# A change to a kernel

A Trainium2 kernel in Tile for eight cores. Each change is traced through the code before it is run; then its result is given, and at the end why.

## The inputs

From the reference program:

~~~python
kernel_name = 'mk_sandwich_d2_jaxref_r8_82e15a'
~~~

The reference program's inputs, by name, type and shape, before any split over the cores:

~~~text
L0_attn_x: bfloat16 [4, 1024, 128]
L0_attn_Wq: bfloat16 [128, 128]
L0_attn_Wk: bfloat16 [128, 128]
L0_attn_Wv: bfloat16 [128, 128]
L0_attn_Wo: bfloat16 [128, 128]
L0_ffn_centroids: bfloat16 [8, 128]
L0_ffn_ln_g: bfloat16 [8, 128]
L0_ffn_ln_b: bfloat16 [8, 128]
L0_ffn_w1: bfloat16 [8, 512, 128]
L0_ffn_b1: bfloat16 [8, 512]
L0_ffn_w2: bfloat16 [8, 128, 512]
L0_ffn_b2: bfloat16 [8, 128]
L1_attn_W_qkv: bfloat16 [128, 384]
L1_attn_b_qkv: bfloat16 [384]
L1_attn_W_proj: bfloat16 [128, 128]
L1_attn_b_proj: bfloat16 [128]
L1_ffn_ln_scale: bfloat16 [128]
L1_ffn_ln_bias: bfloat16 [128]
L1_ffn_attn_w: bfloat16 [128, 128]
L1_ffn_attn_b: bfloat16 [128]
L1_ffn_gate_w: bfloat16 [8, 128]
L1_ffn_w1: bfloat16 [8, 128, 512]
L1_ffn_b1: bfloat16 [8, 512]
L1_ffn_w2: bfloat16 [8, 512, 128]
L1_ffn_b2: bfloat16 [8, 128]
L1_ffn_next_w: bfloat16 [128, 128]
L1_ffn_next_b: bfloat16 [128]
~~~

## The kernel

This version passes the check below.

~~~python
import numpy as np
from concourse import mybir
import concourse.bass as bass
from concourse.replica_groups import get_hbm_peer
A = mybir.ActivationFunctionType
OP = mybir.AluOpType
F16 = mybir.dt.float16
F32 = mybir.dt.float32
BF = mybir.dt.bfloat16
EPS = 1e-5
SC = 8 ** -0.5
T_A = float(np.log(0.85 / 0.15))
T_B = float(np.log(0.95 / 0.05))
T_C = float(np.log(0.25 / 0.75))
T_D = float(np.log(0.1 / 0.9))
def input_shard_spec():
    return {
        "L0_attn_x": (("core_a", "core_b"), None, None),
        "L1_ffn_w1": ("core_b", None, None),
        "L1_ffn_b1": ("core_b", None),
        "L1_ffn_w2": ("core_b", None, None),
        "L1_ffn_b2": ("core_b", None),
    }
def _tables():
    import ml_dtypes
    inv = (1.0 / 10000.0 ** (np.arange(0, 8, 2, dtype=np.float32) / 8)).astype(np.float32)
    f = np.outer(np.arange(1024, dtype=np.float32), inv)
    e = np.concatenate([f, f], -1)
    cs = np.stack([np.tile(np.cos(e).T, (16, 1)), np.tile(np.sin(e).T, (16, 1))], 1)
    cs = cs.reshape(128, 2, 4, 256).transpose(0, 2, 1, 3).astype(np.float16)
    p = np.arange(128)
    ident = np.eye(128, dtype=np.float32)
    rot = np.zeros((128, 128), np.float32)
    for c in range(64):
        rot[2 * c + 1, 2 * c] = -1.0
        rot[2 * c, 2 * c + 1] = 1.0
    k = p[:, None]
    q = np.arange(64)[None]
    neg = np.concatenate([np.where(k <= 2 * q + par, 0.0, -1e30) for par in range(2)], 1)
    maskc = ((p[:, None] % 32) // 8 == np.arange(4)[None]).astype(np.float32)
    b16 = np.concatenate([ident, rot, neg, maskc], 1).astype(ml_dtypes.bfloat16)
    delta = np.zeros((4, 4, 128), np.float16)
    for r in range(4):
        delta[r, r] = 1
    return np.ascontiguousarray(cs), b16, delta.reshape(4, 512)
def kernel(tc, ins, outs):
    nc = tc.nc
    out = outs[0]
    cs_np, b16_np, delta_np = _tables()
    cs_d = nc.inline_tensor(cs_np, name="cs_tab")
    b16_d = nc.inline_tensor(b16_np, name="b16_tab")
    dl_d = nc.inline_tensor(delta_np, name="dl_tab")
    with tc.sbuf_pool(name="cst", bufs=1) as cp, tc.sbuf_pool(name="wk", bufs=3) as wp, \
         tc.psum_pool(name="ps", bufs=1) as pp:
        body(tc, nc, ins, out, cs_d, b16_d, dl_d, cp, wp, pp)
def body(tc, nc, ins, out, cs_d, b16_d, dl_d, cp, wp, pp):
    V, S, G, T = nc.vector, nc.scalar, nc.gpsimd, nc.tensor
    x_d = ins["L0_attn_x"][0]
    def ct(shape, dt, name):
        return cp.tile(shape, dt, name=name)
    def pst(shape, dt=F32, tag="m", bufs=3):
        return pp.tile(shape, dt, name="ps_" + tag, tag=tag, bufs=bufs)
    def wt(shape, dt, name, bufs=3):
        return wp.tile(shape, dt, name=name, tag=name, bufs=bufs)
    x_sb = ct([128, 4, 2, 128], BF, "x_sb")
    xk = x_d.rearrange("(g p q) d -> p g q d", p=128, q=2)
    wn = ct([128, 4, 128], BF, "wn")
    b16 = ct([128, 388], BF, "b16")
    ident = ct([128, 128], F16, "ident")
    cs = ct([128, 4, 2, 256], F16, "cs")
    nc.sync.dma_start(x_sb[:, 0], xk[:, 0])
    nc.scalar.dma_start(b16[:], b16_d[:])
    nc.sync.dma_start(wn[:, 0], ins["L0_attn_Wk"][:])
    nc.scalar.dma_start(wn[:, 1], ins["L0_attn_Wq"][:])
    nc.sync.dma_start(cs[:, 0], cs_d[:, 0])
    nc.scalar.dma_start(wn[:, 2], ins["L0_attn_Wv"][:])
    nc.sync.dma_start(x_sb[:, 1:4], xk[:, 1:4])
    nc.sync.dma_start(wn[:, 3], ins["L0_attn_Wo"][:])
    nc.sync.dma_start(cs[:, 1:4], cs_d[:, 1:4])
    pid = nc.partition_id()
    par = pid % 2
    identb = b16[:, 0:128]
    rows = ct([128, 128], BF, "rows")
    V.memset(rows[:], 0.0)
    def row(r, ap):
        n = ap.shape[0]
        nc.sync.dma_start(rows[r:r + n, :], ap)
    w1T = ct([128, 8, 512], BF, "w1T")
    w2T = ct([128, 4, 8, 128], BF, "w2T")
    row(0, ins["L0_ffn_centroids"][:])
    row(8, ins["L0_ffn_ln_g"][:])
    row(16, ins["L0_ffn_ln_b"][:])
    nc.sync.dma_start_transpose(w1T[:].rearrange("p e f -> p (e f)"), ins["L0_ffn_w1"][:].flatten_outer_dims())
    w2f = ins["L0_ffn_w2"][:].flatten_outer_dims()
    for t in range(4):
        nc.sync.dma_start_transpose(w2T[:, t].rearrange("p e d -> p (e d)"), w2f[:, 128 * t:128 * t + 128])
    b1n = ct([8, 512], BF, "b1n")
    nc.sync.dma_start(b1n[:], ins["L0_ffn_b1"][:])
    b2p = ct([16, 128], BF, "b2p")
    V.memset(b2p[:], 0.0)
    nc.sync.dma_start(b2p[8:16, :], ins["L0_ffn_b2"][:])
    row(56, ins["L1_attn_b_qkv"].rearrange("(a d) -> a d", d=128))
    row(59, ins["L1_ffn_ln_scale"].rearrange("(a d) -> a d", a=1))
    row(60, ins["L1_ffn_ln_bias"].rearrange("(a d) -> a d", a=1))
    row(61, ins["L1_ffn_attn_b"].rearrange("(a d) -> a d", a=1))
    row(62, ins["L1_ffn_b2"][:])
    brow = ct([1, 256], BF, "brow")
    nc.sync.dma_start(brow[:, 0:128], ins["L1_ffn_next_b"].rearrange("(a d) -> a d", a=1))
    nc.sync.dma_start(brow[:, 128:256], ins["L1_attn_b_proj"].rearrange("(a d) -> a d", a=1))
    b1L1 = ct([4, 4, 128], BF, "b1L1")
    nc.sync.dma_start(b1L1[:], ins["L1_ffn_b1"].rearrange("e (t f) -> t e f", f=128))
    delta4 = ct([4, 512], F16, "delta4")
    nc.sync.dma_start(delta4[:], dl_d[:])
    wqkv = ct([128, 384], BF, "wqkv")
    nc.sync.dma_start(wqkv[:], ins["L1_attn_W_qkv"][:])
    wproj = ct([128, 128], BF, "wproj")
    nc.sync.dma_start(wproj[:], ins["L1_attn_W_proj"][:])
    awT = ct([128, 2, 128], BF, "awT")
    nc.sync.dma_start_transpose(awT[:, 0], ins["L1_ffn_attn_w"][:])
    nc.sync.dma_start_transpose(awT[:, 1], ins["L1_ffn_next_w"][:])
    w1b = ct([128, 4, 512], BF, "w1b")
    nc.sync.dma_start(w1b[:], ins["L1_ffn_w1"].rearrange("e d f -> d e f"))
    w2b = ct([128, 4, 4, 128], BF, "w2b")
    nc.sync.dma_start(w2b[:], ins["L1_ffn_w2"].rearrange("e (t f) d -> f e t d", f=128))
    ET = mybir.EngineType
    with tc.manual_schedule(engines={ET.PE, ET.Activation, ET.DVE, ET.Pool}):
        compute(**{k: v for k, v in locals().items() if k not in ("k",)})
def compute(tc, nc, out, cp, wp, pp, V, S, G, T, ct, pst, wt, x_sb, wn, b16, ident, identb, cs, par, rows, w1T, w2T, b1n, b2p,
            brow, b1L1, delta4, wqkv, wproj, awT, w1b, w2b, **_):
    pw = ct([128, 16], F32, "pw")
    V.memset(pw[:], -0.5)
    V.memset(pw[:, 10:11], 0.5)
    warm = ct([128, 1], F32, "warm")
    S.activation(warm[:], pw[:, 0:1], A.Exp)
    ones = ct([128, 128], F16, "ones")
    V.memset(ones[:], 1.0)
    zer = ct([128, 264], F16, "zer")
    V.memset(zer[:], 0.0)
    mv = ct([128, 8, 2], F32, "mv")
    rs = ct([128, 8], F32, "rs")
    xnT = ct([128, 1024], F16, "xnT")
    kT = ct([128, 1024], F16, "kT")
    qc = ct([128, 4, 4, 128], F16, "qc")
    va = ct([128, 8, 16, 9], F16, "va")
    lnbM = ct([128, 136], BF, "lnbM")
    b1p = ct([16, 4, 128], F16, "b1p")
    v3 = ct([128, 8, 129], F16, "v3")
    G.memset(va[:, :, :, 8:9], 1.0)
    G.memset(lnbM[:], 0.0)
    G.memset(b1p[:], 0.0)
    G.memset(v3[:, :, 128:129], 1.0)
    def stats(mv, src):
        st = wt([128, 6], F32, "bnst", 6)
        V.bn_stats(st[:], src)
        V.bn_aggr(mv, st[:])
    wqk = ct([128, 2, 256], BF, "wqk")
    wvo = ct([128, 2, 128], BF, "wvo")
    mk = ct([128, 4], F32, "mk")
    cmn = ct([128, 64], BF, "cmn")
    def prep_stats(ks):
        for k in ks:
            stats(mv[:, k], x_sb[:, k // 2, k % 2])
        n = len(ks)
        ve = wt([128, 8], F32, "ve")
        V.tensor_scalar(ve[:, 0:n], mv[:, ks[0]:ks[0] + n, 1], EPS, None, OP.add)
        G.tensor_tensor(rs[:, ks[0]:ks[0] + n], ve[:, 0:n], pw[:, 0:n], OP.pow)
    def prep(g):
        first = g == 0
        C = S.copy if first else V.tensor_copy
        tp = pst([128, 2, 128], F16)
        for k in (2 * g, 2 * g + 1):
            xn = wt([128, 128], F16, "xn")
            V.tensor_scalar(xn[:], x_sb[:, g, k % 2], mv[:, k, 0:1], rs[:, k:k + 1], OP.subtract, OP.mult)
            T.transpose(tp[:, k % 2], xn[:], ident[:])
        yield
        gs = slice(256 * g, 256 * g + 256)
        C(xnT[:, gs].rearrange("p (k q) -> p q k", q=2), tp[:])
        yield
        kp = pst([128, 2, 256])
        T.matmul(kp[:, 0], lhsT=wqk[:, 0, 0:128], rhs=xnT[:, gs], start=True, stop=True)
        T.matmul(kp[:, 1], lhsT=wqk[:, 0, 128:256], rhs=xnT[:, gs], start=True, stop=True)
        yield
        t2 = wt([128, 2, 256], F16, "t2")
        V.tensor_tensor(t2[:], kp[:], cs[:, g], OP.mult)
        E = V if first else G
        E.tensor_tensor(kT[:, gs], t2[:, 0], t2[:, 1], OP.add)
        own = xnT[:, gs].rearrange("p (k q) -> p q k", q=2)[:, bass.ds(par, 1), :].rearrange("p o k -> p (o k)")
        qp = pst([128, 2, 128])
        T.matmul(qp[:, 0], lhsT=wqk[:, 1, 0:128], rhs=own, start=True, stop=True)
        T.matmul(qp[:, 1], lhsT=wqk[:, 1, 128:256], rhs=own, start=True, stop=True)
        yield
        t3 = wt([128, 2, 128], F16, "t3")
        csv = cs[:, g].rearrange("p i (k q) -> p i q k", q=2)[:, :, bass.ds(par, 1), :].rearrange("p i o k -> p i (o k)")
        V.tensor_tensor(t3[:], qp[:], csv, OP.mult)
        qr = wt([128, 128], F16, "qr")
        E.tensor_tensor(qr[:], t3[:, 0], t3[:, 1], OP.add)
        vp = pst([128, 2, 128])
        for k in range(2):
            T.matmul(vp[:, k], lhsT=xnT[:, 256 * g + 128 * k:256 * g + 128 * k + 128], rhs=wvo[:, 0], start=True, stop=True)
        if not first:
            yield
        for c in range(4):
            V.tensor_scalar(qc[:, g, c], qr[:], mk[:, c:c + 1], None, OP.mult)
        C(va[:, 2 * g:2 * g + 2, :, 0:8], vp[:].rearrange("p k (h d) -> p k h d", d=8))
        yield
    x1 = ct([128, 4, 128], F32, "x1")
    otile = {}
    last_pv = {}
    def units(g):
        kbs = [2 * g, 2 * g + 1] + list(range(2 * g))
        return [(g, kb, hf, i == len(kbs) - 1 and hf == 1) for i, kb in enumerate(kbs) for hf in range(2)]
    def scores(u):
        g, kb, hf, _ = u
        n = 64 if kb == 2 * g + 1 else 128
        st = pst([128, 2, 512], tag="st", bufs=2)
        diag = kb >= 2 * g
        for jj in range(2):
            j = 2 * hf + jj
            T.matmul(st[:, jj, 0:4 * n], lhsT=kT[32 * j:32 * j + 32, 128 * kb:128 * kb + 128],
                     rhs=qc[32 * j:32 * j + 32, g, :, 128 - n:128], start=True, stop=not diag)
        if diag:
            for jj in range(2):
                T.matmul(st[:, jj, 0:4 * n].rearrange("p (c q) -> p c q", c=4)[:, :, 0:64], lhsT=identb,
                         rhs=cmn[:].unsqueeze(1).to_broadcast([128, 4, 64]), start=False, stop=True)
        return st
    def expo(u, st):
        g, kb, hf, _ = u
        n = 64 if kb == 2 * g + 1 else 128
        pt = wt([128, 2, 512], BF, "pt", 4)
        S.activation(pt[:, :, 0:4 * n], st[:, :, 0:4 * n], A.Exp, scale=SC)
        return pt
    def pvmm(u, pt):
        g, kb, hf, last = u
        n = 64 if kb == 2 * g + 1 else 128
        if g not in otile:
            otile[g] = pst([128, 16, 9], tag="o", bufs=1)
            T.matmul(otile[g][:].rearrange("p h d -> p (h d)"), lhsT=zer[:, 0:128], rhs=zer[:, 0:144], start=True, stop=False, skip_group_check=True)
        o = otile[g]
        for c in range(4):
            for jj in range(2):
                h = 4 * (2 * hf + jj) + c
                T.matmul(o[128 - n:128, h, :], lhsT=pt[:, jj, n * c:n * c + n], rhs=va[:, kb, h, :],
                         start=False, stop=(last and c == 3 and jj == 1), skip_group_check=True)
    def rstd(src, tagm, n=1):
        m = wt([128, 2], F32, tagm + "m")
        stats(m[:], src)
        e = wt([128, 2], F32, tagm + "e")
        V.tensor_scalar(e[:, 0:1], m[:, 1:2], EPS, None, OP.add)
        G.tensor_tensor(e[:, 1:2], e[:, 0:1], pw[:, 0:1], OP.pow)
        return m, e
    cT = ct([128, 128], F32, "cT")
    cT16 = ct([128, 16], F16, "cT16")
    w1g = ct([128, 8, 512], F16, "w1g")
    def prep2():
        tp = pst([128, 128], BF)
        T.transpose(tp[:], rows[:], identb)
        yield
        V.tensor_copy(cT[:], tp[:])
        V.tensor_copy(cT16[:, 0:8], cT[:, 0:8])
        V.tensor_copy(lnbM[:, 0:136:17], cT[:, 16:24])
        yield
        for e in range(8):
            V.tensor_scalar(w1g[:, e], w1T[:, e], cT[:, 8 + e:9 + e], None, OP.mult)
            if e % 2:
                yield
        bp = pst([16, 512])
        for e in range(8):
            T.matmul(bp[:], lhsT=lnbM[:, 16 * e:16 * e + 16], rhs=w1T[:, e], start=(e == 0), stop=(e == 7))
        yield
        V.tensor_tensor(b1p[0:8].rearrange("p t f -> p (t f)"), bp[0:8], b1n[:], OP.add)
        yield
    x2 = ct([128, 4, 128], F32, "x2")
    x3T = ct([128, 512], F16, "x3T")
    def stage2(g):
        tail = g == 3
        C = S.copy if tail else V.tensor_copy
        o = otile[g]
        rc = wt([128, 16], F32, "rc")
        V.reciprocal(rc[:], o[:, :, 8])
        on = wt([128, 16, 8], F16, "on")
        V.tensor_tensor(on[:], o[:, :, 0:8], rc[:].unsqueeze(2).to_broadcast([128, 16, 8]), OP.mult)
        yield
        tp = pst([128, 128], F16)
        T.transpose(tp[:], on[:].rearrange("p h d -> p (h d)"), ident[:])
        yield
        oT = wt([128, 128], F16, "oT")
        C(oT[:], tp[:])
        yield
        ao = pst([128, 128])
        T.matmul(ao[:], lhsT=oT[:], rhs=wvo[:, 1], start=True, stop=True)
        yield
        m, e = rstd(ao[:], "l1")
        yield
        t = wt([128, 128], F32, "lat")
        V.tensor_scalar(t[:], ao[:], m[:, 0:1], e[:, 1:2], OP.subtract, OP.mult)
        V.tensor_tensor(x1[:, g], t[:], x_sb[:, g, bass.ds(par, 1)].rearrange("p o d -> p (o d)"), OP.add)
        m = wt([128, 2], F32, "l2m")
        stats(m[:], x1[:, g])
        e2 = wt([128, 3], F32, "l2e")
        V.tensor_scalar(e2[:, 0:1], m[:, 1:2], EPS, None, OP.add)
        V.tensor_scalar(e2[:, 1:3], m[:, 1:2].to_broadcast([128, 2]), 1.0 + EPS, EPS * EPS, OP.mult, OP.add)
        r = wt([128, 3], F32, "l2r")
        G.tensor_tensor(r[:], e2[:], pw[:, 8:11], OP.pow)
        yield
        z = wt([128, 128], F16, "z")
        V.tensor_scalar(z[:], x1[:, g], m[:, 0:1], r[:, 1:2], OP.subtract, OP.mult)
        rho = wt([128, 1], F32, "rho")
        V.tensor_tensor(rho[:], r[:, 0:1], r[:, 2:3], OP.mult)
        yield
        tp = pst([128, 128], F16)
        T.transpose(tp[:], z[:], ident[:])
        xs = wt([128, 128], F16, "xs")
        G.tensor_scalar(xs[:], z[:], rho[:, 0:1], None, OP.mult)
        yield
        zT = wt([128, 128], F16, "zT")
        C(zT[:], tp[:])
        yield
        af = pst([128, 8])
        T.matmul(af[:], lhsT=zT[:], rhs=cT16[:, 0:8], start=True, stop=True)
        yield
        mx = wt([128, 4], F32, "mx")
        V.reduce_max(mx[:, 0:1], af[:], axis=mybir.AxisListType.X)
        w16 = wt([128, 16], F16, "w16")
        V.tensor_scalar(w16[:, 0:8], af[:], mx[:, 0:1], None, OP.is_equal)
        V.tensor_tensor(mx[:, 1:2], mx[:, 0:1], rho[:, 0:1], OP.mult)
        yield
        zTe = wt([128, 8, 128], F16, "zTe", 2)
        for i in range(2):
            M = pst([128, 4, 128])
            for e in range(4):
                T.matmul(M[:, e], lhsT=w16[:, 4 * i + e:4 * i + e + 1].to_broadcast([128, 128]), rhs=ident[:], start=True, stop=True)
            if i == 0:
                S.activation(mx[:, 2:3], mx[:, 1:2], A.Exp, scale=-1.0)
            yield
            V.tensor_tensor(zTe[:, 4 * i:4 * i + 4], M[:], zT[:].unsqueeze(1).to_broadcast([128, 4, 128]), OP.mult)
            if i == 0:
                V.tensor_scalar(mx[:, 3:4], mx[:, 2:3], 1.0, None, OP.add)
                V.reciprocal(mx[:, 2:3], mx[:, 3:4])
                V.tensor_scalar(w16[:, 8:16], w16[:, 0:8], mx[:, 2:3], None, OP.mult)
        w32 = wt([128, 8], F32, "w32")
        V.tensor_scalar(w32[:], w16[:, 0:8], mx[:, 2:3], None, OP.mult)
        tp2 = pst([16, 128], F16)
        T.transpose(tp2[:], w16[:], ident[:])
        yield
        ohT = wt([16, 128], F16, "ohT")
        C(ohT[:], tp2[:])
        h = pst([128, 4, 128])
        hs = wt([128, 4, 128], F16, "hs", 2)
        for t in range(4):
            for e in range(8):
                T.matmul(h[:, t], lhsT=w1g[:, e, 128 * t:128 * t + 128], rhs=zTe[:, e], start=(e == 0), stop=False)
            if t % 2 == 0 and not tail:
                T.matmul(h[:, t], lhsT=b1p[:, t], rhs=ohT[:], start=False, stop=True)
                yield
            else:
                T.matmul(h[:, t], lhsT=b1p[:, t], rhs=ohT[:], start=False, stop=True)
        yield
        if tail:
            V.tensor_scalar(hs[:, 0:2], h[:, 0:2], 0.0, None, OP.max)
            S.activation(hs[:, 2:4], h[:, 2:4], A.Relu)
        else:
            V.tensor_scalar(hs[:], h[:], 0.0, None, OP.max)
        yield
        ys = wt([128, 8, 128], F16, "ys", 2)
        yy = []
        for i in range(2):
            y = pst([128, 4, 128])
            for t in range(4):
                T.matmul(y[:].rearrange("p e d -> p (e d)"), lhsT=hs[:, t], rhs=w2T[:, t, 4 * i:4 * i + 4].rearrange("p e d -> p (e d)"), start=(t == 0), stop=(t == 3))
            if tail and i == 0:
                for e in range(4):
                    S.activation(ys[:, e], y[:, e], A.Copy, scale=w32[:, e:e + 1])
            else:
                yield
                V.tensor_tensor(ys[:, 4 * i:4 * i + 4], y[:], w32[:, 4 * i:4 * i + 4].unsqueeze(2).to_broadcast([128, 4, 128]), OP.mult)
        yield
        os_ = pst([128, 128])
        T.matmul(os_[:], lhsT=ident[:], rhs=xs[:], start=True, stop=False)
        T.matmul(os_[:], lhsT=ohT[:], rhs=b2p[:], start=False, stop=False)
        for e in range(8):
            T.matmul(os_[:], lhsT=ident[:], rhs=ys[:, e], start=False, stop=(e == 7))
        yield
        m, e = rstd(os_[:], "l3")
        yield
        t = wt([128, 128], F32, "lat")
        V.tensor_scalar(t[:], os_[:], m[:, 0:1], e[:, 1:2], OP.subtract, OP.mult)
        V.tensor_tensor(x2[:, g], t[:], x1[:, g], OP.add)
        m, e = rstd(x2[:, g], "l4")
        yield
        xn3 = wt([128, 128], F16, "xn3")
        V.tensor_scalar(xn3[:], x2[:, g], m[:, 0:1], e[:, 1:2], OP.subtract, OP.mult)
        yield
        tp = pst([128, 128], F16)
        T.transpose(tp[:], xn3[:], ident[:])
        yield
        C(x3T[:, 128 * g:128 * g + 128], tp[:])
        yield
    x3oA = ct([128, 384], F16, "x3oA")
    x3oB = ct([128, 128], F16, "x3oB")
    def exchange(cols, dst, stream):
        with tc.collective(replica_groups=[list(range(8))], shared_outs=[dst[:]], sems=1, stream=stream) as cc:
            for arm in tc.SwitchCoreId([mybir.EngineType.Pool], n=128):
                peer = get_hbm_peer(arm.pa)
                cc.remote_dma(dst[:], x3T[:, cols], remote_sem=cc.sems[0], pid=peer.peer_pid,
                              routing_id=peer.peer_routing_id, dma_engine_mask=peer.peer_dma_mask)
            yield
            cc.wait_inc(cc.sems[0], 16, acquire=[dst[:]])
    wvp = ct([128, 128], F16, "wvp")
    prb = ct([128, 128], F32, "prb")
    awg = ct([128, 128], F16, "awg")
    ab = ct([128, 1], F32, "ab")
    nrow = ct([1, 4, 128], F16, "nrow")
    def consts():
        wvT = ct([128, 128], BF, "wvT")
        tpv = pst([128, 128], BF)
        T.transpose(tpv[:], wqkv[:, 256:384], identb)
        yield
        V.tensor_copy(wvT[:], tpv[:])
        b16T = ct([128, 6], BF, "b16T")
        V.tensor_copy(b16T[:, 0:1], cT[:, 58:59])
        V.tensor_copy(b16T[:, 1:2], cT[:, 60:61])
        V.tensor_copy(b16T[:, 2:6], cT[:, 62:66])
        V.tensor_scalar(awg[:], awT[:, 0], cT[:, 59:60], None, OP.mult)
        yield
        pv = pst([128, 128])
        T.matmul(pv[:], lhsT=wvT[:], rhs=wproj[:], start=True, stop=True)
        yield
        V.tensor_copy(wvp[:], pv[:])
        pb = pst([1, 128])
        T.matmul(pb[:], lhsT=b16T[:, 0:1], rhs=wproj[:], start=True, stop=True)
        yield
        prow = ct([1, 128], F16, "prow")
        V.tensor_tensor(prow[:], pb[:], brow[:, 128:256], OP.add)
        yield
        pb2 = pst([128, 128])
        T.matmul(pb2[:], lhsT=ones[0:1, :], rhs=prow[:], start=True, stop=True)
        yield
        V.tensor_copy(prb[:], pb2[:])
        ap_ = pst([128, 1])
        T.matmul(ap_[:], lhsT=awT[:, 0], rhs=b16T[:, 1:2], start=True, stop=True)
        yield
        V.tensor_tensor(ab[:], ap_[:], cT[:, 61:62], OP.add)
        nb = pst([1, 4, 128])
        for g in range(4):
            T.matmul(nb[:, g], lhsT=b16T[:, 2 + g:3 + g], rhs=awT[:, 1], start=True, stop=True)
        yield
        V.tensor_tensor(nrow[:], nb[:], brow[:, 0:128].unsqueeze(1).to_broadcast([1, 4, 128]), OP.add)
        yield
    q3 = ct([128, 512], F16, "q3")
    k3 = ct([128, 8, 128], F16, "k3")
    pj = []
    npv = [0, 0]
    def s3q(c0, n):
        qp = pst([128, 512])
        T.matmul(qp[:, 0:n], lhsT=wqkv[:, 0:128], rhs=x3T[:, c0:c0 + n], start=True, stop=True)
        yield
        S.activation(q3[:, c0:c0 + n], qp[:, 0:n], A.Identity, bias=cT[:, 56:57])
    def s3kv(src, b0, n):
        kp = pst([128, 512])
        T.matmul(kp[:, 0:n], lhsT=wqkv[:, 128:256], rhs=src, start=True, stop=True)
        yield
        S.activation(k3[:, b0:b0 + n // 128].rearrange("p b k -> p (b k)"), kp[:, 0:n], A.Identity, bias=cT[:, 57:58])
        vp = pst([128, 4, 128])
        for k in range(n // 128):
            T.matmul(vp[:, k], lhsT=src[:, 128 * k:128 * k + 128], rhs=wvp[:], start=True, stop=True)
        yield
        V.tensor_copy(v3[:, b0:b0 + n // 128, 0:128], vp[:, 0:n // 128])
    def unit(nb_, w, segs):
        st = pst([128, 2, 512], tag="st", bufs=2)
        flat = st[:].rearrange("p a b -> p (a b)")
        vw = flat[:, 0:w] if nb_ == 1 else st[:, :, 0:w]
        for (b, c, kb, q0, qn) in segs:
            T.matmul(st[:, b, c:c + qn], lhsT=k3[:, kb], rhs=q3[:, q0:q0 + qn], start=True, stop=True)
        W = nb_ * w
        def tl(name, dt=F16):
            t = wt([128, 1024], dt, name, 2)
            return t[:, 0:W], (t[:, 0:W] if nb_ == 1 else t[:, 0:W].rearrange("p (a b) -> p a b", a=nb_))
        s16, s16v = tl("s16")
        S.activation(s16v, vw, A.Copy, scale=SC)
        yield
        ms = []
        for i, (thr, op, lo) in enumerate(((T_C, OP.is_ge, 0.3), (T_D, OP.is_ge, 1.0 / 3.0), (T_A, OP.is_gt, 2.0 / 3.0), (T_B, OP.is_gt, 0.75))):
            mm, _ = tl(f"mm{i}")
            V.tensor_scalar(mm, s16, thr, lo, op, OP.max)
            ms.append(mm)
            if i == 1:
                V.tensor_tensor(ms[0], ms[0], ms[1], OP.mult)
        V.tensor_tensor(ms[2], ms[2], ms[3], OP.mult)
        yield
        V.tensor_tensor(ms[0], ms[0], ms[2], OP.mult)
        V.tensor_tensor(s16, ms[0], s16, OP.mult)
        p3, _ = tl("p3", BF)
        S.activation(p3, s16, A.Exp, scale=2.0)
        yield
        for (b, c, kb, q0, qn) in segs:
            off = b * w + c if nb_ > 1 else b * 512 + c
            for i in range(qn // 128):
                g = q0 // 128 + i
                npv[g // 2] += 1
                T.matmul(pj[g // 2][:, g % 2], lhsT=p3[:, off + 128 * i:off + 128 * i + 128], rhs=v3[:, kb],
                         start=False, stop=(npv[g // 2] == 16), skip_group_check=True)
        yield
    x3 = ct([128, 4, 128], F32, "x3")
    fins = {}
    def lnstat2(src):
        m = wt([128, 2, 2], F32, "s4m")
        for i in range(2):
            stats(m[:, i], src[:, i])
        return m
    def rstd2(src):
        m = lnstat2(src)
        e = wt([128, 2, 2], F32, "s4f")
        V.tensor_scalar(e[:, 0], m[:, :, 1], EPS, None, OP.add)
        G.tensor_tensor(e[:, 1], e[:, 0], pw[:, 0:2], OP.pow)
        return m, e
    def norm_add2(dst, src, res, m, e):
        t = wt([128, 2, 128], F32, "s4t")
        for i in range(2):
            V.tensor_scalar(t[:, i], src[:, i], m[:, i, 0:1], e[:, 1, i:i + 1], OP.subtract, OP.mult)
        V.tensor_tensor(dst, t[:], res, OP.add)
    def stage4(hf):
        g0 = 2 * hf
        rden = wt([128, 2], F32, "rden")
        V.reciprocal(rden[:], pj[hf][:, :, 128])
        u = wt([128, 2, 128], F32, "u4")
        for i in range(2):
            V.scalar_tensor_tensor(u[:, i], pj[hf][:, i, 0:128], rden[:, i:i + 1], prb[:], OP.mult, OP.add)
        m, e = rstd2(u)
        yield
        xx = x3[:, g0:g0 + 2]
        norm_add2(xx, u, x2[:, g0:g0 + 2], m, e)
        m = lnstat2(xx)
        e = wt([128, 4], F32, "s4e")
        V.tensor_scalar(e[:, 0:2], m[:, :, 1], EPS, None, OP.add)
        V.tensor_scalar(e[:, 2:4], m[:, :, 1], 1.0 + EPS, EPS * EPS, OP.mult, OP.add)
        r = wt([128, 4], F32, "s4r")
        G.tensor_tensor(r[:], e[:], pw[:, 0:4], OP.pow)
        yield
        z = wt([128, 2, 128], F16, "z4")
        fl = wt([128, 2, 128], F16, "fl4")
        tp = pst([128, 2, 128], F16)
        for i in range(2):
            V.tensor_scalar(z[:, i], xx[:, i], m[:, i, 0:1], r[:, 2 + i:3 + i], OP.subtract, OP.mult)
            T.transpose(tp[:, i], z[:, i], ident[:])
        for i in range(2):
            V.tensor_scalar(fl[:, i], xx[:, i], m[:, i, 0:1], r[:, i:i + 1], OP.subtract, OP.mult)
        yield
        zT = wt([128, 2, 128], F16, "zT4")
        S.copy(zT[:], tp[:])
        yield
        xa = pst([128, 2, 128])
        for i in range(2):
            T.matmul(xa[:, i], lhsT=fl[:, i], rhs=ident[:], start=True, stop=False)
            T.matmul(xa[:, i], lhsT=awg[:], rhs=zT[:, i], start=False, stop=True)
        yield
        xaT = wt([128, 2, 128], F16, "xaT4")
        V.tensor_scalar(xaT[:], xa[:], ab[:, 0:1], None, OP.add)
        yield
        hss = []
        for i in range(2):
            g = g0 + i
            h = pst([128, 2, 512], tag="st", bufs=2)
            T.matmul(h[:, 0], lhsT=b1L1[:, g], rhs=delta4[:], start=True, stop=False)
            for t in range(4):
                T.matmul(h[:, 0, 128 * t:128 * t + 128], lhsT=w1b[:, g, 128 * t:128 * t + 128], rhs=xaT[:, i], start=False, stop=(t == 3))
            hs = wt([128, 4, 128], F16, "hs4", 4)
            S.activation(hs[:].rearrange("p t q -> p (t q)"), h[:, 0], A.Gelu)
            hss.append(hs)
        yield
        eo = pst([128, 2, 128])
        for i in range(2):
            g = g0 + i
            for t in range(4):
                T.matmul(eo[:, i], lhsT=w2b[:, g, t], rhs=hss[i][:, t], start=(t == 0), stop=(t == 3))
        yield
        eoT = wt([128, 2, 128], F16, "eoT")
        V.tensor_copy(eoT[:], eo[:])
        yield
        no = pst([128, 2, 128])
        for i in range(2):
            T.matmul(no[:, i], lhsT=ones[0:1, :], rhs=nrow[:, g0 + i], start=True, stop=False)
            T.matmul(no[:, i], lhsT=eoT[:, i], rhs=awT[:, 1], start=False, stop=True)
        gl = wt([128, 2, 128], F32, "gl4")
        S.activation(gl[:], no[:], A.Gelu)
        yield
        m, e = rstd2(gl)
        yield
        fin = ct([128, 2, 128], BF, f"fin{hf}")
        norm_add2(fin[:], gl, xx, m, e)
        fins[hf] = fin
        yield
    def drain(gen):
        for _ in gen:
            pass
    def step(active, n=1):
        for _ in range(n):
            for gen in list(active):
                try:
                    next(gen)
                except StopIteration:
                    active.remove(gen)
    V.tensor_copy(ident[:], identb)
    V.tensor_copy(mk[:], b16[:, 384:388])
    prep_stats([0, 1])
    wps = pst([128, 2, 256])
    for a in range(2):
        T.matmul(wps[:, a], lhsT=wn[:, a], rhs=b16[:, 0:256], start=True, stop=True)
    S.copy(wqk[:], wps[:])
    V.tensor_copy(cmn[:], b16[:, 256:384].rearrange("p (q i) -> p q i", q=2)[:, bass.ds(par, 1), :].rearrange("p o i -> p (o i)"))
    def wtrans(a):
        wps2 = pst([128, 128], BF)
        T.transpose(wps2[:], wn[:, 2 + a], identb)
        (V.tensor_copy if a else S.copy)(wvo[:, a], wps2[:])
    p0 = prep(0)
    next(p0)
    wtrans(0)
    drain(p0)
    prep_stats([2, 3])
    gens = {g: prep(g) for g in (1, 2, 3)}
    us = [u for g in range(4) for u in units(g)]
    st = scores(us[0])
    active = [gens[1]]
    s2 = {}
    for i, u in enumerate(us):
        g = u[0]
        pt = expo(u, st)
        if i + 1 < len(us):
            ng = us[i + 1][0]
            if ng in gens and ng != g:
                drain(gens.pop(ng))
            st = scores(us[i + 1])
        step(active)
        pvmm(u, pt)
        if u[3]:
            s2[g] = stage2(g)
            if g == 3:
                break
            active.append(s2[g])
            if g == 0:
                wtrans(1)
                active.append(prep2())
                prep_stats([4, 5, 6, 7])
                active.insert(0, gens[2])
            if g == 1:
                active.insert(0, gens[3])
                active.append(consts())
        step(active)
    step(active, 99)
    drain(s2[3])
    for c0, dst, nm in ((slice(0, 384), x3oA, "pairA"), (slice(384, 512), x3oB, "pairB")):
        drain(exchange(c0, dst, nm))
    drain(s3q(0, 512))
    drain(s3kv(x3T[:], 0, 512))
    drain(s3kv(x3oA[:], 4, 384))
    drain(s3kv(x3oB[:], 7, 128))
    for i in range(2):
        pj.append(pst([128, 2, 129], tag="o", bufs=1) if i == 0 else pst([128, 2, 129]))
        T.matmul(pj[i][:].rearrange("p g d -> p (g d)"), lhsT=zer[:, 0:128], rhs=zer[:, 0:258], start=True, stop=False, skip_group_check=True)
    us3 = [unit(2, 512, [(0, 0, 2 * u, 0, 512), (1, 0, 2 * u + 1, 0, 512)]) for u in range(4)]
    act3 = []
    for u in us3:
        act3.append(u)
        step(act3, 2)
    step(act3, 9)
    h4 = [stage4(0), stage4(1)]
    step(h4, 20)
    ov = out.rearrange("c (g p q) d -> g p c (q d)", g=4, q=2)
    for g in range(4):
        every = ct([128, 8, 128], BF, f"every{g}")
        with tc.collective(replica_groups=[list(range(8))], shared_outs=[every[:]], sems=1, stream=f"out{g}") as cc:
            inc = cc.remote_dma_broadcast_einops(every[:], fins[g // 2][:, g % 2], remote_sem=cc.sems[0], repeat="R p f -> S p R f")
            cc.wait_inc(cc.sems[0], inc, acquire=[every[:]])
        [nc.sync, nc.scalar][g % 2].dma_start(ov[g], every[:].rearrange("p (c q) d -> p c (q d)", q=2))
~~~

## The check

Each version is built for the chip and then run in the instruction-level simulator with its race detector on. The run must end, and the outputs must be finite and agree with the reference within bounds. A version can fail by a data race, a semaphore race, a deadlock, NaN or inf, wrong values, a read of memory that it has not written, or a refusal by the build. The simulator fills memory that was never written with NaN and refuses most reads of bytes that still belong to an earlier tile. Tile gives a tile its slot at its first write; tiles of one tag take their slots in the order in which the code first writes them, while other ready work may be reordered; a deadlock over slots is found when the kernel is built. The race detector takes semaphore waits and drains, with what follows from them, as order. Queue order serves between TensorE's matmuls and transposes, except in the row-tile case below; on another engine it does not order a compute instruction's write after an earlier compute instruction's read, whatever the distance. It also counts as data races, when nothing orders them, two engines on one PSUM bank and 32-partition quadrant, reads included; two matmuls from different row tiles of one tiling mode into one bank and quadrant; and two Pool instructions in which different Q7 cores both read or both write the same 16 partitions, the cores being counted from each operand's start partition. A wait on an engine's compute instruction covers its earlier compute instructions. Most reads of SBUF or PSUM bytes last written under another tensor's name are refused, padding included.

## Change 1, to the kernel above

~~~diff
--- before.py
+++ after.py
@@ -167,42 +167,50 @@
     def prep(g):
         first = g == 0
         C = S.copy if first else V.tensor_copy
-        tp = pst([128, 2, 128], F16)
+        xns = []
         for k in (2 * g, 2 * g + 1):
             xn = wt([128, 128], F16, "xn")
             V.tensor_scalar(xn[:], x_sb[:, g, k % 2], mv[:, k, 0:1], rs[:, k:k + 1], OP.subtract, OP.mult)
-            T.transpose(tp[:, k % 2], xn[:], ident[:])
-        yield
+            xns.append(xn)
+        yield 0.8
+        tp = pst([128, 2, 128], F16)
+        for k in range(2):
+            T.transpose(tp[:, k], xns[k][:], ident[:])
+        yield 0.5
         gs = slice(256 * g, 256 * g + 256)
         C(xnT[:, gs].rearrange("p (k q) -> p q k", q=2), tp[:])
-        yield
-        kp = pst([128, 2, 256])
-        T.matmul(kp[:, 0], lhsT=wqk[:, 0, 0:128], rhs=xnT[:, gs], start=True, stop=True)
-        T.matmul(kp[:, 1], lhsT=wqk[:, 0, 128:256], rhs=xnT[:, gs], start=True, stop=True)
-        yield
-        t2 = wt([128, 2, 256], F16, "t2")
-        V.tensor_tensor(t2[:], kp[:], cs[:, g], OP.mult)
-        E = V if first else G
-        E.tensor_tensor(kT[:, gs], t2[:, 0], t2[:, 1], OP.add)
+        yield 0.6
         own = xnT[:, gs].rearrange("p (k q) -> p q k", q=2)[:, bass.ds(par, 1), :].rearrange("p o k -> p (o k)")
         qp = pst([128, 2, 128])
         T.matmul(qp[:, 0], lhsT=wqk[:, 1, 0:128], rhs=own, start=True, stop=True)
         T.matmul(qp[:, 1], lhsT=wqk[:, 1, 128:256], rhs=own, start=True, stop=True)
-        yield
+        kp = pst([128, 2, 256])
+        T.matmul(kp[:, 0], lhsT=wqk[:, 0, 0:128], rhs=xnT[:, gs], start=True, stop=True)
+        T.matmul(kp[:, 1], lhsT=wqk[:, 0, 128:256], rhs=xnT[:, gs], start=True, stop=True)
+        yield 0.8
         t3 = wt([128, 2, 128], F16, "t3")
         csv = cs[:, g].rearrange("p i (k q) -> p i q k", q=2)[:, :, bass.ds(par, 1), :].rearrange("p i o k -> p i (o k)")
         V.tensor_tensor(t3[:], qp[:], csv, OP.mult)
+        E = V if first else G
+        t2 = wt([128, 2, 256], F16, "t2")
         qr = wt([128, 128], F16, "qr")
+        V.tensor_tensor(t2[:], kp[:], cs[:, g], OP.mult)
         E.tensor_tensor(qr[:], t3[:, 0], t3[:, 1], OP.add)
+        E.tensor_tensor(kT[:, gs], t2[:, 0], t2[:, 1], OP.add)
         vp = pst([128, 2, 128])
         for k in range(2):
             T.matmul(vp[:, k], lhsT=xnT[:, 256 * g + 128 * k:256 * g + 128 * k + 128], rhs=wvo[:, 0], start=True, stop=True)
-        if not first:
-            yield
-        for c in range(4):
-            V.tensor_scalar(qc[:, g, c], qr[:], mk[:, c:c + 1], None, OP.mult)
+        yield 1.2
+        if first:
+            for c in range(4):
+                if c < 2:
+                    V.tensor_scalar(qc[:, g, c], qr[:], mk[:, c:c + 1], None, OP.mult)
+                else:
+                    S.activation(qc[:, g, c], qr[:], A.Copy, scale=mk[:, c:c + 1])
+        else:
+            G.tensor_tensor(qc[:, g], qr[:].unsqueeze(1).to_broadcast([128, 4, 128]), mk[:].unsqueeze(2).to_broadcast([128, 4, 128]), OP.mult)
         C(va[:, 2 * g:2 * g + 2, :, 0:8], vp[:].rearrange("p k (h d) -> p k h d", d=8))
-        yield
+        yield 1.5
     x1 = ct([128, 4, 128], F32, "x1")
     otile = {}
     last_pv = {}
@@ -254,21 +262,22 @@
     def prep2():
         tp = pst([128, 128], BF)
         T.transpose(tp[:], rows[:], identb)
-        yield
+        yield 0.5
         V.tensor_copy(cT[:], tp[:])
         V.tensor_copy(cT16[:, 0:8], cT[:, 0:8])
         V.tensor_copy(lnbM[:, 0:136:17], cT[:, 16:24])
-        yield
+        yield 0.8
         for e in range(8):
             V.tensor_scalar(w1g[:, e], w1T[:, e], cT[:, 8 + e:9 + e], None, OP.mult)
-            if e % 2:
-                yield
+            yield 0.5
         bp = pst([16, 512])
         for e in range(8):
             T.matmul(bp[:], lhsT=lnbM[:, 16 * e:16 * e + 16], rhs=w1T[:, e], start=(e == 0), stop=(e == 7))
-        yield
+            if e == 3:
+                yield 0.9
+        yield 1.2
         V.tensor_tensor(b1p[0:8].rearrange("p t f -> p (t f)"), bp[0:8], b1n[:], OP.add)
-        yield
+        yield 0.5
     x2 = ct([128, 4, 128], F32, "x2")
     x3T = ct([128, 512], F16, "x3T")
     def stage2(g):
@@ -279,21 +288,22 @@
         V.reciprocal(rc[:], o[:, :, 8])
         on = wt([128, 16, 8], F16, "on")
         V.tensor_tensor(on[:], o[:, :, 0:8], rc[:].unsqueeze(2).to_broadcast([128, 16, 8]), OP.mult)
-        yield
+        yield 0.7
         tp = pst([128, 128], F16)
         T.transpose(tp[:], on[:].rearrange("p h d -> p (h d)"), ident[:])
-        yield
+        yield 0.35
         oT = wt([128, 128], F16, "oT")
         C(oT[:], tp[:])
-        yield
+        yield 0.4
         ao = pst([128, 128])
         T.matmul(ao[:], lhsT=oT[:], rhs=wvo[:, 1], start=True, stop=True)
-        yield
+        yield 0.35
         m, e = rstd(ao[:], "l1")
-        yield
+        yield 1.5
         t = wt([128, 128], F32, "lat")
         V.tensor_scalar(t[:], ao[:], m[:, 0:1], e[:, 1:2], OP.subtract, OP.mult)
         V.tensor_tensor(x1[:, g], t[:], x_sb[:, g, bass.ds(par, 1)].rearrange("p o d -> p (o d)"), OP.add)
+        yield 0.65
         m = wt([128, 2], F32, "l2m")
         stats(m[:], x1[:, g])
         e2 = wt([128, 3], F32, "l2e")
@@ -301,100 +311,103 @@
         V.tensor_scalar(e2[:, 1:3], m[:, 1:2].to_broadcast([128, 2]), 1.0 + EPS, EPS * EPS, OP.mult, OP.add)
         r = wt([128, 3], F32, "l2r")
         G.tensor_tensor(r[:], e2[:], pw[:, 8:11], OP.pow)
-        yield
+        yield 1.8
         z = wt([128, 128], F16, "z")
         V.tensor_scalar(z[:], x1[:, g], m[:, 0:1], r[:, 1:2], OP.subtract, OP.mult)
         rho = wt([128, 1], F32, "rho")
         V.tensor_tensor(rho[:], r[:, 0:1], r[:, 2:3], OP.mult)
-        yield
+        yield 0.45
         tp = pst([128, 128], F16)
         T.transpose(tp[:], z[:], ident[:])
+        yield 0.35
+        zT = wt([128, 128], F16, "zT")
+        C(zT[:], tp[:])
         xs = wt([128, 128], F16, "xs")
         G.tensor_scalar(xs[:], z[:], rho[:, 0:1], None, OP.mult)
-        yield
-        zT = wt([128, 128], F16, "zT")
-        C(zT[:], tp[:])
-        yield
+        yield 0.4
         af = pst([128, 8])
         T.matmul(af[:], lhsT=zT[:], rhs=cT16[:, 0:8], start=True, stop=True)
-        yield
+        yield 0.3
         mx = wt([128, 4], F32, "mx")
         V.reduce_max(mx[:, 0:1], af[:], axis=mybir.AxisListType.X)
         w16 = wt([128, 16], F16, "w16")
         V.tensor_scalar(w16[:, 0:8], af[:], mx[:, 0:1], None, OP.is_equal)
         V.tensor_tensor(mx[:, 1:2], mx[:, 0:1], rho[:, 0:1], OP.mult)
-        yield
+        yield 0.5
         zTe = wt([128, 8, 128], F16, "zTe", 2)
-        for i in range(2):
-            M = pst([128, 4, 128])
-            for e in range(4):
-                T.matmul(M[:, e], lhsT=w16[:, 4 * i + e:4 * i + e + 1].to_broadcast([128, 128]), rhs=ident[:], start=True, stop=True)
-            if i == 0:
-                S.activation(mx[:, 2:3], mx[:, 1:2], A.Exp, scale=-1.0)
-            yield
-            V.tensor_tensor(zTe[:, 4 * i:4 * i + 4], M[:], zT[:].unsqueeze(1).to_broadcast([128, 4, 128]), OP.mult)
-            if i == 0:
-                V.tensor_scalar(mx[:, 3:4], mx[:, 2:3], 1.0, None, OP.add)
-                V.reciprocal(mx[:, 2:3], mx[:, 3:4])
-                V.tensor_scalar(w16[:, 8:16], w16[:, 0:8], mx[:, 2:3], None, OP.mult)
+        M = pst([128, 4, 128])
+        for e in range(4):
+            T.matmul(M[:, e], lhsT=w16[:, e:e + 1].to_broadcast([128, 128]), rhs=ident[:], start=True, stop=True)
+        S.activation(mx[:, 2:3], mx[:, 1:2], A.Exp, scale=-1.0)
+        yield 0.5
+        V.tensor_tensor(zTe[:, 0:4], M[:], zT[:].unsqueeze(1).to_broadcast([128, 4, 128]), OP.mult)
+        M = pst([128, 4, 128])
+        for e in range(4):
+            T.matmul(M[:, e], lhsT=w16[:, 4 + e:5 + e].to_broadcast([128, 128]), rhs=ident[:], start=True, stop=True)
+        yield 0.6
+        V.tensor_tensor(zTe[:, 4:8], M[:], zT[:].unsqueeze(1).to_broadcast([128, 4, 128]), OP.mult)
+        V.tensor_scalar(mx[:, 3:4], mx[:, 2:3], 1.0, None, OP.add)
+        V.reciprocal(mx[:, 2:3], mx[:, 3:4])
+        V.tensor_scalar(w16[:, 8:16], w16[:, 0:8], mx[:, 2:3], None, OP.mult)
         w32 = wt([128, 8], F32, "w32")
         V.tensor_scalar(w32[:], w16[:, 0:8], mx[:, 2:3], None, OP.mult)
-        tp2 = pst([16, 128], F16)
-        T.transpose(tp2[:], w16[:], ident[:])
-        yield
-        ohT = wt([16, 128], F16, "ohT")
-        C(ohT[:], tp2[:])
+        yield 0.9
         h = pst([128, 4, 128])
         hs = wt([128, 4, 128], F16, "hs", 2)
+        ohT = wt([16, 128], F16, "ohT")
         for t in range(4):
             for e in range(8):
-                T.matmul(h[:, t], lhsT=w1g[:, e, 128 * t:128 * t + 128], rhs=zTe[:, e], start=(e == 0), stop=False)
-            if t % 2 == 0 and not tail:
-                T.matmul(h[:, t], lhsT=b1p[:, t], rhs=ohT[:], start=False, stop=True)
-                yield
-            else:
-                T.matmul(h[:, t], lhsT=b1p[:, t], rhs=ohT[:], start=False, stop=True)
-        yield
+                T.matmul(h[:, t], lhsT=w1g[:, e, 128 * t:128 * t + 128], rhs=zTe[:, e], start=(e == 0 and t == 0), stop=False, skip_group_check=True)
+            if t == 0:
+                tp2 = pst([16, 128], F16)
+                T.transpose(tp2[:], w16[:], ident[:])
+                C(ohT[:], tp2[:])
+            if t < 3:
+                yield 0.5
+            if t == 1 or t == 3:
+                for t_ in (t - 1, t):
+                    T.matmul(h[:, t_], lhsT=b1p[:, t_], rhs=ohT[:], start=False, stop=(t_ == 3), skip_group_check=True)
+        yield 0.4
         if tail:
             V.tensor_scalar(hs[:, 0:2], h[:, 0:2], 0.0, None, OP.max)
             S.activation(hs[:, 2:4], h[:, 2:4], A.Relu)
         else:
             V.tensor_scalar(hs[:], h[:], 0.0, None, OP.max)
-        yield
+        yield 0.8
         ys = wt([128, 8, 128], F16, "ys", 2)
-        yy = []
         for i in range(2):
             y = pst([128, 4, 128])
             for t in range(4):
                 T.matmul(y[:].rearrange("p e d -> p (e d)"), lhsT=hs[:, t], rhs=w2T[:, t, 4 * i:4 * i + 4].rearrange("p e d -> p (e d)"), start=(t == 0), stop=(t == 3))
+            yield 1.1
             if tail and i == 0:
                 for e in range(4):
                     S.activation(ys[:, e], y[:, e], A.Copy, scale=w32[:, e:e + 1])
             else:
-                yield
                 V.tensor_tensor(ys[:, 4 * i:4 * i + 4], y[:], w32[:, 4 * i:4 * i + 4].unsqueeze(2).to_broadcast([128, 4, 128]), OP.mult)
-        yield
+        yield 0.8
         os_ = pst([128, 128])
         T.matmul(os_[:], lhsT=ident[:], rhs=xs[:], start=True, stop=False)
         T.matmul(os_[:], lhsT=ohT[:], rhs=b2p[:], start=False, stop=False)
         for e in range(8):
             T.matmul(os_[:], lhsT=ident[:], rhs=ys[:, e], start=False, stop=(e == 7))
-        yield
+        yield 0.8
         m, e = rstd(os_[:], "l3")
-        yield
+        yield 1.5
         t = wt([128, 128], F32, "lat")
         V.tensor_scalar(t[:], os_[:], m[:, 0:1], e[:, 1:2], OP.subtract, OP.mult)
         V.tensor_tensor(x2[:, g], t[:], x1[:, g], OP.add)
+        yield 0.65
         m, e = rstd(x2[:, g], "l4")
-        yield
+        yield 1.5
         xn3 = wt([128, 128], F16, "xn3")
         V.tensor_scalar(xn3[:], x2[:, g], m[:, 0:1], e[:, 1:2], OP.subtract, OP.mult)
-        yield
+        yield 0.4
         tp = pst([128, 128], F16)
         T.transpose(tp[:], xn3[:], ident[:])
-        yield
+        yield 0.35
         C(x3T[:, 128 * g:128 * g + 128], tp[:])
-        yield
+        yield 0.4
     x3oA = ct([128, 384], F16, "x3oA")
     x3oB = ct([128, 128], F16, "x3oB")
     def exchange(cols, dst, stream):
@@ -403,8 +416,9 @@
                 peer = get_hbm_peer(arm.pa)
                 cc.remote_dma(dst[:], x3T[:, cols], remote_sem=cc.sems[0], pid=peer.peer_pid,
                               routing_id=peer.peer_routing_id, dma_engine_mask=peer.peer_dma_mask)
-            yield
+            yield 3.5
             cc.wait_inc(cc.sems[0], 16, acquire=[dst[:]])
+        yield 0.2
     wvp = ct([128, 128], F16, "wvp")
     prb = ct([128, 128], F32, "prb")
     awg = ct([128, 128], F16, "awg")
@@ -414,38 +428,38 @@
         wvT = ct([128, 128], BF, "wvT")
         tpv = pst([128, 128], BF)
         T.transpose(tpv[:], wqkv[:, 256:384], identb)
-        yield
+        yield 0.8
         V.tensor_copy(wvT[:], tpv[:])
         b16T = ct([128, 6], BF, "b16T")
         V.tensor_copy(b16T[:, 0:1], cT[:, 58:59])
         V.tensor_copy(b16T[:, 1:2], cT[:, 60:61])
         V.tensor_copy(b16T[:, 2:6], cT[:, 62:66])
         V.tensor_scalar(awg[:], awT[:, 0], cT[:, 59:60], None, OP.mult)
-        yield
+        yield 0.8
         pv = pst([128, 128])
         T.matmul(pv[:], lhsT=wvT[:], rhs=wproj[:], start=True, stop=True)
-        yield
+        yield 0.8
         V.tensor_copy(wvp[:], pv[:])
         pb = pst([1, 128])
         T.matmul(pb[:], lhsT=b16T[:, 0:1], rhs=wproj[:], start=True, stop=True)
-        yield
+        yield 0.8
         prow = ct([1, 128], F16, "prow")
         V.tensor_tensor(prow[:], pb[:], brow[:, 128:256], OP.add)
-        yield
+        yield 0.8
         pb2 = pst([128, 128])
         T.matmul(pb2[:], lhsT=ones[0:1, :], rhs=prow[:], start=True, stop=True)
-        yield
+        yield 0.8
         V.tensor_copy(prb[:], pb2[:])
         ap_ = pst([128, 1])
         T.matmul(ap_[:], lhsT=awT[:, 0], rhs=b16T[:, 1:2], start=True, stop=True)
-        yield
+        yield 0.8
         V.tensor_tensor(ab[:], ap_[:], cT[:, 61:62], OP.add)
         nb = pst([1, 4, 128])
         for g in range(4):
             T.matmul(nb[:, g], lhsT=b16T[:, 2 + g:3 + g], rhs=awT[:, 1], start=True, stop=True)
-        yield
+        yield 0.8
         V.tensor_tensor(nrow[:], nb[:], brow[:, 0:128].unsqueeze(1).to_broadcast([1, 4, 128]), OP.add)
-        yield
+        yield 0.8
     q3 = ct([128, 512], F16, "q3")
     k3 = ct([128, 8, 128], F16, "k3")
     pj = []
@@ -453,18 +467,20 @@
     def s3q(c0, n):
         qp = pst([128, 512])
         T.matmul(qp[:, 0:n], lhsT=wqkv[:, 0:128], rhs=x3T[:, c0:c0 + n], start=True, stop=True)
-        yield
+        yield 0.4
         S.activation(q3[:, c0:c0 + n], qp[:, 0:n], A.Identity, bias=cT[:, 56:57])
+        yield 0.6
     def s3kv(src, b0, n):
         kp = pst([128, 512])
         T.matmul(kp[:, 0:n], lhsT=wqkv[:, 128:256], rhs=src, start=True, stop=True)
-        yield
+        yield 0.4
         S.activation(k3[:, b0:b0 + n // 128].rearrange("p b k -> p (b k)"), kp[:, 0:n], A.Identity, bias=cT[:, 57:58])
         vp = pst([128, 4, 128])
         for k in range(n // 128):
             T.matmul(vp[:, k], lhsT=src[:, 128 * k:128 * k + 128], rhs=wvp[:], start=True, stop=True)
-        yield
+        yield 0.6
         V.tensor_copy(v3[:, b0:b0 + n // 128, 0:128], vp[:, 0:n // 128])
+        yield 0.3
     def unit(nb_, w, segs):
         st = pst([128, 2, 512], tag="st", bufs=2)
         flat = st[:].rearrange("p a b -> p (a b)")
@@ -473,11 +489,12 @@
             T.matmul(st[:, b, c:c + qn], lhsT=k3[:, kb], rhs=q3[:, q0:q0 + qn], start=True, stop=True)
         W = nb_ * w
         def tl(name, dt=F16):
-            t = wt([128, 1024], dt, name, 2)
+            t = wt([128, 1024], dt, name, 4)
             return t[:, 0:W], (t[:, 0:W] if nb_ == 1 else t[:, 0:W].rearrange("p (a b) -> p a b", a=nb_))
         s16, s16v = tl("s16")
+        yield 0.5
         S.activation(s16v, vw, A.Copy, scale=SC)
-        yield
+        yield 0.3 + W / 1000
         ms = []
         for i, (thr, op, lo) in enumerate(((T_C, OP.is_ge, 0.3), (T_D, OP.is_ge, 1.0 / 3.0), (T_A, OP.is_gt, 2.0 / 3.0), (T_B, OP.is_gt, 0.75))):
             mm, _ = tl(f"mm{i}")
@@ -486,12 +503,13 @@
             if i == 1:
                 V.tensor_tensor(ms[0], ms[0], ms[1], OP.mult)
         V.tensor_tensor(ms[2], ms[2], ms[3], OP.mult)
-        yield
+        yield 0.5 + W * 0.0023
         V.tensor_tensor(ms[0], ms[0], ms[2], OP.mult)
         V.tensor_tensor(s16, ms[0], s16, OP.mult)
         p3, _ = tl("p3", BF)
+        yield 0.3 + W * 0.0012
         S.activation(p3, s16, A.Exp, scale=2.0)
-        yield
+        yield 0.3 + W / 1000
         for (b, c, kb, q0, qn) in segs:
             off = b * w + c if nb_ > 1 else b * 512 + c
             for i in range(qn // 128):
@@ -499,7 +517,7 @@
                 npv[g // 2] += 1
                 T.matmul(pj[g // 2][:, g % 2], lhsT=p3[:, off + 128 * i:off + 128 * i + 128], rhs=v3[:, kb],
                          start=False, stop=(npv[g // 2] == 16), skip_group_check=True)
-        yield
+        yield 0.4
     x3 = ct([128, 4, 128], F32, "x3")
     fins = {}
     def lnstat2(src):
@@ -592,13 +610,23 @@
     def drain(gen):
         for _ in gen:
             pass
-    def step(active, n=1):
-        for _ in range(n):
-            for gen in list(active):
-                try:
-                    next(gen)
-                except StopIteration:
-                    active.remove(gen)
+    class Stream:
+        def __init__(self, gen, t):
+            self.gen, self.ready, self.done = gen, t, False
+        def hop(self, t):
+            try:
+                self.ready = t + next(self.gen)
+            except StopIteration:
+                self.done = True
+    def step(active, t):
+        for s_ in list(active):
+            if s_.ready <= t and not s_.done:
+                s_.hop(t)
+            if s_.done:
+                active.remove(s_)
+    def finish_(s_):
+        while not s_.done:
+            s_.hop(0)
     V.tensor_copy(ident[:], identb)
     V.tensor_copy(mk[:], b16[:, 384:388])
     prep_stats([0, 1])
@@ -606,47 +634,53 @@
     for a in range(2):
         T.matmul(wps[:, a], lhsT=wn[:, a], rhs=b16[:, 0:256], start=True, stop=True)
     S.copy(wqk[:], wps[:])
-    V.tensor_copy(cmn[:], b16[:, 256:384].rearrange("p (q i) -> p q i", q=2)[:, bass.ds(par, 1), :].rearrange("p o i -> p (o i)"))
     def wtrans(a):
         wps2 = pst([128, 128], BF)
         T.transpose(wps2[:], wn[:, 2 + a], identb)
         (V.tensor_copy if a else S.copy)(wvo[:, a], wps2[:])
     p0 = prep(0)
-    next(p0)
+    for _ in range(4):
+        next(p0)
     wtrans(0)
     drain(p0)
+    V.tensor_copy(cmn[:], b16[:, 256:384].rearrange("p (q i) -> p q i", q=2)[:, bass.ds(par, 1), :].rearrange("p o i -> p (o i)"))
     prep_stats([2, 3])
-    gens = {g: prep(g) for g in (1, 2, 3)}
     us = [u for g in range(4) for u in units(g)]
     st = scores(us[0])
-    active = [gens[1]]
+    prep_stats([4, 5, 6, 7])
+    preps = {1: Stream(prep(1), 0.0), 2: Stream(prep(2), 2.0), 3: Stream(prep(3), 6.0)}
+    active = [preps[1], preps[2], preps[3]]
+    weights = Stream(prep2(), 3.0)
+    active.append(weights)
+    t = 0.0
     s2 = {}
     for i, u in enumerate(us):
         g = u[0]
         pt = expo(u, st)
         if i + 1 < len(us):
             ng = us[i + 1][0]
-            if ng in gens and ng != g:
-                drain(gens.pop(ng))
+            if ng in preps and ng != g:
+                finish_(preps.pop(ng))
             st = scores(us[i + 1])
-        step(active)
+        dur = 0.5 if u[1] == 2 * g + 1 else 0.92
+        step(active, t)
         pvmm(u, pt)
         if u[3]:
-            s2[g] = stage2(g)
-            if g == 3:
-                break
-            active.append(s2[g])
+            s2[g] = Stream(stage2(g), t + dur)
             if g == 0:
                 wtrans(1)
-                active.append(prep2())
-                prep_stats([4, 5, 6, 7])
-                active.insert(0, gens[2])
+            active.append(s2[g])
             if g == 1:
-                active.insert(0, gens[3])
-                active.append(consts())
-        step(active)
-    step(active, 99)
-    drain(s2[3])
+                finish_(weights)
+                active.append(Stream(consts(), t + 4))
+        step(active, t + dur / 2)
+        t += dur
+    while any(not s2[g].done for g in (0, 1, 2)):
+        step(active, t)
+        t += 0.2
+    while not s2[3].done:
+        step(active, t)
+        t += 0.2
     for c0, dst, nm in ((slice(0, 384), x3oA, "pairA"), (slice(384, 512), x3oB, "pairB")):
         drain(exchange(c0, dst, nm))
     drain(s3q(0, 512))
@@ -656,14 +690,17 @@
     for i in range(2):
         pj.append(pst([128, 2, 129], tag="o", bufs=1) if i == 0 else pst([128, 2, 129]))
         T.matmul(pj[i][:].rearrange("p g d -> p (g d)"), lhsT=zer[:, 0:128], rhs=zer[:, 0:258], start=True, stop=False, skip_group_check=True)
-    us3 = [unit(2, 512, [(0, 0, 2 * u, 0, 512), (1, 0, 2 * u + 1, 0, 512)]) for u in range(4)]
-    act3 = []
-    for u in us3:
-        act3.append(u)
-        step(act3, 2)
-    step(act3, 9)
+    us3 = [Stream(unit(2, 512, [(0, 0, 2 * u, 0, 512), (1, 0, 2 * u + 1, 0, 512)]), t + 2.5 * u) for u in range(4)]
+    while us3:
+        step(us3, t)
+        t += 0.2
     h4 = [stage4(0), stage4(1)]
-    step(h4, 20)
+    while h4:
+        for gen in list(h4):
+            try:
+                next(gen)
+            except StopIteration:
+                h4.remove(gen)
     ov = out.rearrange("c (g p q) d -> g p c (q d)", g=4, q=2)
     for g in range(4):
         every = ct([128, 8, 128], BF, f"every{g}")
~~~

### Trace

1. The hunks in order.
   - `prep`: both `xn` are built before `tp`; `qp` and `kp` (tag `m`) are held together; `qc` comes from DVE/ACT for g=0 and from Pool otherwise.
   - `prep2`: more hops, and `bp` is split over a yield.
   - `stage2`: split hops, unrolled `M`, `h` with one `start`, `tp2` inside `h`, deferred bias matmuls.
   - `exchange`, `consts`, `s3q`, `s3kv`: yields carry delays.
   - `unit`: `tl` goes from 2 to 4 buffers, with one more yield.
   - Driver: `Stream` objects with a clock; `cmn` and `prep_stats([4..7])` move; all preps and `prep2` start early.

2. PSUM total: `st` 2 × 2 banks, `m` 3, `o` 1, so 8 banks, unchanged. `qp` is 1 KiB and `kp` 2 KiB, one bank each.

3. Is `h` right with a single start? `h` is `[128,4,128]` F32, exactly one 2 KiB bank. `start=(e == 0 and t == 0)` clears that bank's bits once. For t=1, e=0 the bits of columns 128..255 are still clear, so it overwrites, and e=1..7 add. The Trainium skill's PSUM page gives this idiom: `first_mm` only on the first matmul in the bank, groups on disjoint columns. The biases for t=0,1 come at t=1 after its yield and those for t=2,3 at t=3; each column range gets exactly one. No other `start` touches the bank while `h` is open, since `tp2` is another tile. Sums are correct.

4. First prep. `for _ in range(4): next(p0)` ends with `qp` and `kp` written. `wps` was read by `S.copy(wqk...)` earlier. `wtrans(0)` takes a third `m` slot and is read at once. Then `drain` reads `qp` and `kp` and writes `vp` with `wvo[:, 0]`, which `wtrans(0)` has filled. `cmn` is written before `scores(us[0])`. Three slots at most.

5. Can the clocked order want a fourth `m` slot while three tiles have readers only later in code? Such a case could close a cycle over slots, so the clock is run by hand (P prep, W weights, S stage2, K consts).
   - t=0: P1 builds xn. 0.92: P1 `tp`. 1.84: read. 2.09: P2 builds xn.
   - t=2.34: `finish_` runs P1 to its end with nothing else held. `wtrans(1)` is read at once.
   - 2.84: S0 reads `o`. 3.30: P2 `tp`, W `tp`. 3.76: S0 `tp` (three). 4.22: all three are read.
   - 4.68: S0 `ao`. 4.93: P2 `qp`, `kp` (three). 5.18: `ao` is read. 6.14: P2 reads both, then writes `vp`.
   - 7.06: P3 `tp` beside `vp` and S0's `ao` (three), and then S0 reads `ao` for the last time. 7.52 and 7.98: `vp` and `tp` are read.

6. Middle. At t=8.44 P2 ends, and `finish_(weights)` runs `bp` alone, so its split cannot trap a slot. At 8.90 P3 writes `qp`, `kp`; at 9.82 they are read and `vp` is written. At 10.28 the S0 and S1 `tp` join `vp` (three), and 10.74 reads two. At 11.20 `vp` is read before `af` and `ao`. From 12.66 K holds one tile. At 14.96 S0 writes `h` and `tp2` beside K's `pv`: exactly three. At 17.72 there are `h`, `pb2`, `af`: three, all read at 18.18. At 19.10 `y` and `M` join `ap_`, then K reads `ap_` before writing `nb`: three.

7. Late. At 20.48 `M` of S1, second `y` of S0, and `tp` of S2: three. The sharp place is S1's `h` with `tp2`: had both S0 and S2 held a tile, `V.tensor_copy` of `tp2` would stand ahead of their readers. S0's `y` is read at 21.65, and S1 starts `h` at 21.90 with only S2's `ao` held, so again three. Afterwards K is gone. S2 starts `h` at 32.06 while S1 holds nothing, and S3 at `h` trails S2 far behind. No fourth tile.

8. Tag `o`, one buffer: `Stream(stage2(g), t + dur)` is ready exactly at the next `t`, the same float sum. `step(active, t)` therefore reads `o` before the next `pvmm` writes the new tile.

9. SBUF tags. Is `xn` (3 buffers, now two held over a yield) exhausted? P1 transposes at 0.92, P2 builds at 2.09 and transposes at 3.30, P3 builds at 6.14. Free each time. `xs` lives long: S0 10.74 to 22.86, S1 17.26 to 29.3, S2 from 27.46, so two at most at once before S3. `zTe` (2): S0 13.12 to 17.72, S1 from 20.02. The `unit` tags have 4 slots for 4 units.

10. Space. The six `[128,1024]` 2-byte tags grow from 24 to 48 KiB. Constants come to about 86 KiB, `pt` 8 KiB, other work tiles about 45 KiB; roughly 187 KiB against about 208. It fits.

11. Operands. Pool's new `qc` multiply reads `qr` and `mk`, both SBUF, broadcast to `[128,4,128]`, as the output; no PSUM operand. All start at partition 0, so each Q7 core keeps its own partitions. `scale=mk[:, c:c + 1]` is a `[128,1]` F32 pointer, which ACT takes.

12. Reads before writes. `prep_stats([4, 5, 6, 7])` fills `mv` and `rs` before P2. `finish_` completes P1, P2, P3 before the `scores` of their group. `w1g`, `cT16`, `b1p` are complete at 8.9, S0 uses them from 11.2, and K reads `cT` at 13.58. `wvo[:, 1]` precedes S0's `ao`. In `stage2` the delayed `t` and `e` are consumed before being rebound; the driver's `t` is separate.

13. Does the tail read of `h[:, 0:2]` overlap PE writes? All writes to the bank precede it in code, and same-bank pairs on two engines are serialised, including DVE against ACT.

14. Last phase. `us3` starts at 2.5 spacing; `st` is written in one hop and read in the next, and two slots suffice. `npv` reaches 16 per `pj` (8 blocks × 2). `exchange` only gains a yield after its block.

15. Nothing found fails. The riskiest new access is `tp2` written while `h` is open and other streams hold `m` slots; the hand clock gives three live at most, closed by S0's read of `y[:]` into `ys` at 21.65 ahead of S1's `h`. The forecast is a pass, with some doubt left for slot counting.

Verdict before the run: it passes the check (chance of passing: 77 in 100).

### Result

The version passed the check.

## Why change 1 passed

A near version deadlocked:

~~~text
concourse.bass_interp.DeadlockException: Deadlock detected!
Tile s16_1924 (needed by I-1925, InstActivation from kernel.py::496) is waiting for a slot of tag 's16' (without tag= or offset=, a tile's tag is its name) of pool 'wk' (bufs=2); all of that tag's slots are held by s16_1891, s16_1906.
If the tiles on a line above must be live at the same time, raise bufs= for their tag or give some of them another tag.
Core 0, ins I-1926, InstActivation from kernel.py::511 deadlocked waiting for instruction I-1925, InstActivation from kernel.py::496 to start in instruction I-1926
[cut]
~~~

From that version to this one:

~~~diff
--- before.py
+++ after.py
@@ -358,5 +358,5 @@
         for t in range(4):
             for e in range(8):
-                T.matmul(h[:, t], lhsT=w1g[:, e, 128 * t:128 * t + 128], rhs=zTe[:, e], start=(e == 0), stop=False)
+                T.matmul(h[:, t], lhsT=w1g[:, e, 128 * t:128 * t + 128], rhs=zTe[:, e], start=(e == 0 and t == 0), stop=False, skip_group_check=True)
             if t == 0:
                 tp2 = pst([16, 128], F16)
@@ -367,5 +367,5 @@
             if t == 1 or t == 3:
                 for t_ in (t - 1, t):
-                    T.matmul(h[:, t_], lhsT=b1p[:, t_], rhs=ohT[:], start=False, stop=True)
+                    T.matmul(h[:, t_], lhsT=b1p[:, t_], rhs=ohT[:], start=False, stop=(t_ == 3), skip_group_check=True)
         yield 0.4
         if tail:
@@ -490,5 +490,5 @@
         W = nb_ * w
         def tl(name, dt=F16):
-            t = wt([128, 1024], dt, name, 2)
+            t = wt([128, 1024], dt, name, 4)
             return t[:, 0:W], (t[:, 0:W] if nb_ == 1 else t[:, 0:W].rearrange("p (a b) -> p a b", a=nb_))
         s16, s16v = tl("s16")
~~~

The tightest new place is the `unit` tags. `us3` starts its four units 2.5 apart, and `step` runs every 0.2. Each unit writes `s16` about 0.6 after its start and reads it last in `S.activation(p3, s16, A.Exp, scale=2.0)`, about 6.6 after its start (0.5, 1.324, 2.855 and 1.529, each rounded up to a step). The third unit's scaling copy falls near 5.6, before the first unit's Exp near 6.6. So three `s16` tiles must live at once, on an Activation queue kept in code order. `t = wt([128, 1024], dt, name, 4)` gives one slot to each of the four units, whatever the clock does.

The near version had 2. Its message names `s16_1924` waiting while `s16_1891` and `s16_1906` hold both slots. The waiting copy (`InstActivation`) blocks the Activation instruction of line 511, the Exp; the first in code order is the first unit's, whose read would free a slot. The rule comes from the message and the code.

The second place is `h`, one PSUM bank with biases added late. `start=(e == 0 and t == 0)` clears its written-bits once. By the Trainium skill's PSUM page, a start on every `t` would clear the bits of `h[:, 0]` before its bias, which would then overwrite the sum; not run.

On a chip. No chip run of this version is shown, and a pass in the simulator leaves that open.

The trace in hindsight. The forecast was right. Step 9 decided it with "The `unit` tags have 4 slots for 4 units", and step 3 closed the single start of `h`. Step 9 did not work out that three `s16` tiles overlap, and step 15 put the main risk at the `m` slots instead.

Step 1 is false where it gives `unit` "one more yield": it goes from four yields to six. Step 12 is false where it has `w1g`, `cT16` and `b1p` "complete at 8.9": `finish_(weights)` runs in the trip at t=8.44. Recounted, the `m` tag never needs a fourth tile at 14.96, 17.72, 19.10, 20.48 or 21.90. The pass settles the slot-counting doubt left in step 15.

To carry over. When bias matmuls are moved behind other groups of the same PSUM bank, check that no later start clears that bank first.
